# A change to a kernel

A Trainium2 kernel in raw Bass. Each change is traced through the code before it is run; then its result is given, and at the end why.

## The inputs

From the reference program:

~~~python
kernel_name = 'mk_prb_d2_jaxref_r8_1b3f9f'
~~~

The reference program's inputs, by name, type and shape:

~~~text
L0_attn_seq: float32 [4, 256, 256]
L0_attn_w_norm: float32 [256]
L0_attn_w_qkv: float32 [256, 6144]
L0_attn_w_out: float32 [2048, 256]
L0_attn_pm: float32 [2, 32, 16, 64]
L0_ffn_weight: float32 [256, 256]
L0_ffn_bias: float32 [256]
L0_ffn_ln_gamma: float32 [256]
L0_ffn_ln_beta: float32 [256]
L1_attn_w_qkv: float32 [2560, 256]
L1_attn_w_o: float32 [256, 2048]
L1_ffn_w_fc: float32 [1024, 256]
L1_ffn_w_proj: float32 [256, 1024]
~~~

## The kernel

This version passes the check below. Parts that the changes do not touch are left out, as marked.

~~~python
from contextlib import ExitStack
import numpy as np
import concourse.bass as bass
from concourse import mybir
F32 = mybir.dt.float32
F32R = mybir.dt.float32r
BF16 = mybir.dt.bfloat16
ALU = mybir.AluOpType
ACT = mybir.ActivationFunctionType
AX = mybir.AxisListType
P = 128
B, SEQ, DIM = 4, 256, 256
KC = DIM // P
H, DH = 32, 64
HKV = 4
# ... lines 16 to 25 left out
ITS = B * HKV
UNITS = 6
# ... lines 28 to 49 left out
def build(nc, seq, w_qkv0, w_out0, pm, w_ffn0, bias0, w_qkv1, w_o1, w_fc, w_proj, vec, const, out):
    with ExitStack() as ctx:
        def sb(name, shape, dt=F32):
            return ctx.enter_context(nc.sbuf_tensor(name, shape, dt))
        def sem(name):
            return ctx.enter_context(nc.semaphore(name))
        bank = [ctx.enter_context(nc.psum_tensor(f"bank{i}", [P, 512], F32)) for i in range(8)]
# ... lines 57 to 63 left out
        tok = sb("tok", [P, 5, 8])
        fstat = sb("fstat", [P, 8, 12])
        fmv = sb("fmv", [P, 8, 2])
        ffac = sb("ffac", [P, 8, 8])
# ... lines 68 to 70 left out
        wscale = sb("wscale", [P, 4])
# ... lines 72 to 79 left out
        def at(name, offset, shape, dt=F32):
            ends[0] = max(ends[0], offset + 4 * int(np.prod(shape[1:])))
            return nc.alloc_sbuf_tensor_at(name, shape, dt, offset=base + offset)
        K = 1024
        y0 = at("y0", 0, [P, B, 2, DIM])
        qkvT = [at(f"qkvT_{w}", 20 * K * i, [P, KC, QKV1], F32R) for i, w in enumerate(("hi", "lo"))]
        xT = [at(f"xT_{w}", 40 * K + 8 * K * i, [P, KC, B * SEQ], F32R) for i, w in enumerate(("hi", "lo"))]
        fcT = at("fcT", 56 * K, [P, KC, FF], F32R)
        projT = at("projT", 64 * K, [P, FF // P, DIM], F32R)
        woT = [at(f"woT_{w}", 72 * K + 16 * K * i, [P, HC, DIM], F32R) for i, w in enumerate(("hi", "lo"))]
        nat_qkv = at("nat_qkv", 20 * K, [P, KC, QKV1])
        nat_fc = at("nat_fc", 56 * K, [P, KC, FF])
        nat_proj = at("nat_proj", 64 * K, [P, FF // P, DIM])
        nat_o = at("nat_o", 88 * K, [P, HC, DIM])
        wq0T = at("wq0T", 104 * K, [P, HC, DIM])
        wout0 = at("wout0", 120 * K, [P, HC, DIM])
        y1 = at("y1", 104 * K, [P, B, 2, DIM])
        ffn_h = [at(f"ffn_h{t}", k * K, [P, FF]) for t, k in enumerate((112, 116, 128, 132, 104, 108, 112, 116))]
        oT = [at(f"oT_{w}", (148 + 4 * j) * K, [P, 4, SEQ], F32R) for j, w in enumerate(("hi", "lo"))]
        q_hi = [at(f"q_hi{i}", k * K, [P, HG // 2, SEQ], F32R) for i, k in enumerate((168, 104))]
        k_pad = [at(f"k_pad{i}", k * K, [P, HKV, 2, P], F32R) for i, k in enumerate((184, 108))]
        qT = [at(f"qT{i}", 120 * K + 8 * K * i, [P, HG, SEQ], F32R) for i in range(2)]
# ... lines 102 to 106 left out
        yT_full = at("yT_full", 156 * K, [P, B, 512])
        split_hi = at("split_hi", 156 * K, [P, 2, SEQ], F32R)
        split_lo = at("split_lo", 158 * K, [P, 2, 2, SEQ], F32R)
        rope_a = at("rope_a", 164 * K, [P, 2, SEQ])
        rope_b = at("rope_b", 166 * K, [P, 2, SEQ])
        kT = [at(f"kT{i}", k * K, [P, HKV, 2, SEQ], F32R) for i, k in enumerate((172, 140))]
# ... lines 113 to 116 left out
        small = at("small", 149 * K, [P, 4, 2 * H * B])
        m0 = at("m0", 153 * K, [2 * H + 1, DIM])
        gT = at("gT", 154 * K, [2 * H, DIM])
        g0 = at("g0", 155 * K, [P, KC, 2 * H])
        xrT = at("xrT", 172 * K, [P, KC, B * P])
        probT0 = at("probT0", 176 * K, [2 * H + 1, B * P])
        nat_ffn0 = at("nat_ffn0", 178 * K, [P, KC, DIM])
        ffn0T = at("ffn0T", 178 * K, [P, KC, DIM], F32R)
# ... lines 125 to 130 stand in the diff
        ld = {n: sem("ld_" + n) for n in ("x", "cst", "vec", "bias", "pm", "ffn0", "o", "fc", "proj", "rope")}
        ld_wq0 = [sem(f"ld_wq0_{i}") for i in range(WQ0_PIECES)]
        ld_wout = [sem(f"ld_wout_{i}") for i in range(WQ0_PIECES)]
# ... lines 134 to 139 stand in the diff
        y0_done, y1_done = sem("y0_done"), sem("y1_done")
# ... lines 141 to 148 stand in the diff
        s0_full, s0_out = sem("s0_full"), sem("s0_out")
        e_in, e_out, prob0, p0_T, p0_done = sem("e_in"), sem("e_out"), sem("prob0"), sem("p0_T"), sem("p0_done")
        o0_full, o0_added = sem("o0_full"), sem("o0_added")
        y1_T, y1_hi, y1_lo = sem("y1_T"), sem("y1_hi"), sem("y1_lo")
        f_fac, f_fc, f_gelu, f_norm, f_y, f_T, f_hi, f_lo, f_out, f_add = (
            sem("f_" + n) for n in ("fac", "fc", "gelu", "norm", "y", "T", "hi", "lo", "out", "add"))
        full = {6: sem("full6"), 7: sem("full7")}
        out_full, out_added = sem("out_full"), sem("out_added")
        v_zero, pad_zero = sem("v_zero"), sem("pad_zero")
        raw_done, rope_done, split_done = sem("raw_done"), sem("rope_done"), sem("split_done")
        turn_landed = [sem(f"turn_landed{i}") for i in range(2)]
        placed = [sem(f"placed{i}") for i in range(2)]
        s_full, s_max, s_exp, t_full, t_hi, t_lo, pv_done = (sem(n) for n in
                                                             ("s_full", "s_max", "s_exp", "t_full", "t_hi", "t_lo", "pv_done"))
        v_hi, v_done, rs_done, s_norm, o_hi, o_done = sem("v_hi"), sem("v_done"), sem("rs_done"), sem("s_norm"), sem("o_hi"), sem("o_done")
        stored = sem("stored")
        block = ctx.enter_context(nc.Block())
        BANK_O, BANK_OUT = 4, 5
        BANKS_S = (0, 1, 7)
        TILES = 8
        STEPS = TILES + 2
        def of_batch(it):
            return it // HKV, it % HKV
        def fills_at(it, u):
            b, g = of_batch(it)
            if u == 3 and it + 2 < ITS:
                return [("q", it + 2, 0)]
            if u == 0 and it + 1 < ITS:
                return [("q", it + 1, 1)]
            if u == 4 and g == 1 and b + 1 < B:
                return [("k", b + 1)]
            if u == 4 and g == 2 and b + 1 < B:
                return [("v", b + 1)]
            return []
        FILLS_IN = {0: [("k", 0)], 1: [("q", 0, 0)], 3: [("q", 0, 1)], 4: [("v", 0)], 6: [("q", 1, 0)]}
# ... lines 184 to 187 left out
        FILL = ([f for step in sorted(FILLS_IN) for f in FILLS_IN[step]]
# ... lines 189 to 192 left out
        BLOCKS = [f for f in FILL if f[0] in ("q", "k")]
# ... lines 194 to 204 left out
        def emptied(engine, f):
            if f[0] == "v":
                engine.wait_ge(v_done, f[1] + 1)
            else:
                engine.wait_ge(raw_done, BLOCK[f] + 1)
# ... lines 210 to 245 left out
        def _(sp):
            sp.dma_start(pmT[:, :, :, :], pm[:, 0:2, :, :]).then_inc(ld["pm"], 16)
            piece = HC // WQ0_PIECES
            sp.dma_start(x[:, :, :, :], seq.rearrange("b (p e) d -> p b e d", e=2)).then_inc(ld["x"], 16)
            for i in range(WQ0_PIECES):
                own = slice(piece * i, piece * i + piece)
                sp.dma_start(wq0T[:, own, :], w_qkv0[:, own, :]).then_inc(ld_wq0[i], 16)
                if i == 1:
                    sp.dma_start(cst[:, 0:C_QC], const[:, 0:C_QC]).then_inc(ld["cst"], 16)
            sp.dma_start(nat_ffn0[:, :, :], w_ffn0).then_inc(ld["ffn0"], 16)
            sp.dma_start(nat_fc[:, :, :], w_fc).then_inc(ld["fc"], 16)
            for i in range(WQ0_PIECES):
                own = slice(piece * i, piece * i + piece)
                sp.dma_start(wout0[:, own, :], w_out0[:, own, :]).then_inc(ld_wout[i], 16)
            sp.dma_start(nat_proj[:, :, :], w_proj).then_inc(ld["proj"], 16)
            for i, own in enumerate((slice(2048, QKV1), slice(0, 1024))):
                sp.dma_start(nat_qkv[:, :, own], w_qkv1[:, :, own]).then_inc(ld_qkv[i], 16)
            sp.dma_start(cst[:, C_QC:C_ALL], const[:, C_QC:C_ALL]).then_inc(ld["rope"], 16)
            sp.dma_start(nat_qkv[:, :, 1024:2048], w_qkv1[:, :, 1024:2048]).then_inc(ld_qkv[2], 16)
            sp.dma_start(nat_o[:, :, :], w_o1).then_inc(ld["o"], 16)
            rows = out.rearrange("b (p e) d -> p b e d", e=2)
            def turn_halves(n):
                sp.wait_ge(raw_done, n + 1)
                if n >= 2:
                    sp.wait_ge(rope_done, rotated(n - 2))
                for h in range(2):
                    sp.dma_start(turned[h:P:2, n % 2, :], raw[1 - h:P:2, n % 2, :]).then_inc(turn_landed[n % 2], 16)
            def place_heads(n):
                what, *which = BLOCKS[n]
                sp.wait_ge(split_done, n + 1)
                if what == "q":
                    it, half = which
                    if it == 1:
                        sp.wait_ge(f_T, 2 * 4)
                    if it >= 2:
                        sp.wait_ge(s_full, (it - 2) * UNITS + 3 * half + 3)
                else:
                    b = which[0]
                    if b >= 2:
                        sp.wait_ge(s_full, (b - 1) * HKV * UNITS)
                for w in range(2):
                    own = slice(DH * w, DH * w + DH)
                    low = split_lo[own, n % 2, :, :].bitcast(F32)
                    if what == "q":
                        high = q_hi[it % 2][own, 2 * half:2 * half + 2, :].bitcast(F32)
                    else:
                        high = split_hi[own, :, :].bitcast(F32)
                    for s, src in enumerate((high, low)):
                        if what == "q":
                            sp.dma_start(qT[it % 2][DH * s:DH * s + DH, 4 * half + w:4 * half + 4:2, :].bitcast(F32), src).then_inc(placed[n % 2], 16)
                        else:
                            for z in range(2):
                                sp.dma_start(kT[b % 2][DH * z:DH * z + DH, w:HKV:2, s, :].bitcast(F32), src).then_inc(placed[n % 2], 16)
                    if what == "k":
                        for z in range(2):
                            sp.dma_start(k_pad[b % 2][DH * z:DH * z + DH, w:HKV:2, z, :].bitcast(F32), low[:, :, 0:P]).then_inc(placed[n % 2], 16)
            turn_halves(0)
            for n in range(len(BLOCKS)):
                if n + 1 < len(BLOCKS):
                    turn_halves(n + 1)
                place_heads(n)
                if BLOCKS[n][0] == "q" and BLOCKS[n][2] == 1 and BLOCKS[n][1] in (7, 11, 15):
                    b = BLOCKS[n][1] // HKV - 1
# ... lines 309 to 316 stand in the diff
            act.dma_start(m0[2 * H:2 * H + 1, :], bias0.rearrange("(a n) -> a n", a=1)).then_inc(ld["bias"], 16)
            act.wait_ge(blk_done, 1)
            nc.scalar.activation(table_use[:, 0:1], table_use[:, 1:2], ACT.Exp)
            def sign(n, w, out, done):
                act.wait_ge(tern_in, n + 1)
                nc.scalar.activation(out, w, ACT.Sign, bias=neg_magic[:, 0:1]).then_inc(done, 1)
            act.wait_ge(g_full, 1)
            nc.scalar.activation(gT[:, :], bank[6][0:2 * H, 0:DIM], ACT.Copy).then_inc(gT_done, 1)
            act.wait_ge(ld["vec"], 16)
            def turned_x(b):
                return bank[b][:, :].rearrange("p (k t) -> p k t", k=KC)
            def keys_x(b):
                act.wait_ge(yT_in, b + 1)
                for k in range(KC):
                    ins = nc.scalar.activation(xrT[:, k, P * b:P * b + P], turned_x(b)[:, k, P:2 * P], ACT.Identity,
                                               scale=vecs[:, 2, k:k + 1])
                ins.then_inc(xr_done, 1)
            def whole_x(b):
                for k in range(KC):
# ... lines 336 to 341 stand in the diff
            nc.scalar.activation(g0[:, :, :], bank[4][:, 0:P].rearrange("p (k n) -> p k n", k=KC), ACT.Copy).then_inc(g_done, 1)
            keys_x(2)
            keys_x(3)
# ... lines 345 to 354 stand in the diff
            act.wait_ge(m_full, 1)
            nc.scalar.activation(m0[0:2 * H, :], bank[7][0:2 * H, 0:DIM], ACT.Copy).then_inc(m_done, 1)
            def weight_hi(n):
                what, j = W_UNITS[n]
# ... lines 359 to 362 left out
                nat, hi, _ = unit_places(n)
                nc.scalar.activation(hi, nat, ACT.Copy).then_inc(w_hi, 1)
            def weights_hi(first, end):
                for n in range(first, end):
# ... lines 367 to 376 stand in the diff
                for k in range(KC):
                    ins = nc.scalar.activation(xT[0][:, k, SEQ * b:SEQ * b + SEQ].rearrange("p (t e) -> p t e", e=2),
                                               ps[:, k, :, :], ACT.Copy)
                ins.then_inc(y1_hi, 1)
            def empty(fills):
                for f in fills:
                    if f[0] != "v":
# ... lines 384 to 387 left out
                        nc.scalar.activation(raw[:, n % 2, :], ps[:, :], ACT.Copy).then_inc(raw_done, 1)
            def gelu(t):
                act.wait_ge(f_fc, t + 1)
                if t % 2 == 0:
                    act.wait_ge(f_fac, t // 2 + 1)
                for half in range(2):
                    ins = nc.scalar.activation(ffn_h[t][:, 512 * half:512 * half + 512],
                                               bank[2 * (t % 2) + half][:, :], ACT.Gelu, scale=ffac[:, t, 0:1])
                ins.then_inc(f_gelu, 1)
            def hidden_hi(t, half):
                if 0 <= t < TILES:
                    act.wait_ge(f_T, 2 * t + half + 1)
                    nc.scalar.activation(hT[t % 2][0][:, 4 * half:4 * half + 4, :],
                                         hidden_bank(half)[:, :].rearrange("p (k n) -> p k n", k=4),
                                         ACT.Copy).then_inc(f_hi, 1)
            def probs(n):
# ... lines 404 to 406 left out
                first = unit_columns(u).start
                for j in range(heads):
                    own = score_bank(n)[:, wide * j:wide * j + wide]
                    ins = nc.scalar.activation(own, own, ACT.Exp, bias=neg_max[it % 2][:, first + j:first + j + 1],
                                               accum_out=sums[it % 2][:, first + j:first + j + 1])
                ins.then_inc(s_exp, 1)
            def probs_T(n):
# ... lines 414 to 416 left out
                nc.scalar.activation(probT[0][:, n % 4, :], bank[2 + n % 2][:, :], ACT.Copy).then_inc(t_hi, 1)
            def heads_hi(it, i):
                act.wait_ge(pv_done, it * 4 + i + 1)
                nc.scalar.activation(group_place(it, i)[0], group_bank(), ACT.Copy).then_inc(o_hi, 1)
# ... lines 421 to 440 left out
            for step in range(STEPS):
# ... lines 442 to 454 left out
                if step == WCOL_STEP:
                    act.wait_ge(wcol_full, 1)
                    nc.scalar.activation(wcol[:, :], bank[6][:, 0:DIM], ACT.Copy).then_inc(wcol_done, 1)
                if step == WCOL_STEP - 2:
                    act.wait_ge(ld["cst"], 16)
                    act.wait_ge(lo0_done, B)
                    nc.scalar.activation(ones_r[:, :], cst[:, C_ONE:C_ONE + P], ACT.Copy).then_inc(ones_done, 1)
# ... lines 462 to 470 left out
        def _(pool):
# ... lines 472 to 476 left out
            for par in range(2):
                own = v[par][:, :].rearrange("p (n d) -> p n d", d=DH)[:, 0:33:2, :]
                pool.memset(own.bitcast(F32), 0.0).then_inc(v_zero, 1)
            pool.wait_ge(zeroed, 3)
            def pad(i):
                for z in range(2):
                    own = k_pad[i][DH * (1 - z):DH * (1 - z) + DH, :, z, :]
                    pool.memset(own.bitcast(F32), 0.0).then_inc(pad_zero, 1)
# ... lines 485 to 491 left out
            def own(ins, n):
                ins.then_inc(rope_done, 1)
                pool.wait_ge(rope_done, n)
            root(tok[:, 0:1, :], 1)
            root(tok[:, 4:5, :], 2)
# ... lines 497 to 500 left out
            def weights_lo(first, end):
                for n in range(first, end):
                    weight_lo(n)
            def batch_root(b):
                own = slice(2 * b, 2 * b + 2)
                root(tok[:, 0:2, own], b + 3)
                pool.wait_ge(root_out, b + 3)
                pool.tensor_tensor(tok[:, 3, own], tok[:, 3, own], tok[:, 0, own], ALU.mult).then_inc(nb_done, 1)
# ... lines 509 to 512 left out
            ins.then_inc(const_done, 1)
            for b in range(B):
                pool.wait_ge(x_hi, b + 1)
                at = slice(SEQ * b, SEQ * b + SEQ)
                pool.tensor_tensor(xT[1][:, :, at], yT_full[:, b, :].rearrange("p (k t) -> p k t", k=KC),
# ... lines 518 to 530 stand in the diff
            batch_root(3)
            normal1(3)
            made = [0]
            def own_done(ins):
                made[0] += 1
                own(ins, made[0])
            def rope_products(n):
                at = C_KC if BLOCKS[n][0] == "k" else C_QC
                cos, sin = (cst[:, a:a + SEQ].rearrange("p (j t) -> p j t", j=1).to_broadcast([P, 2, SEQ]) for a in (at, at + SEQ))
                whole, half = (t[:, n % 2, :].rearrange("p (j t) -> p j t", j=2) for t in (raw, turned))
# ... lines 541 to 543 left out
                pool.tensor_tensor(rope_a[:, :, :], whole, cos, ALU.mult)
                pool.wait_ge(turn_landed[n % 2], 32 * (n // 2 + 1))
                own_done(pool.tensor_tensor(rope_b[:, :, :], half, sin, ALU.mult))
            def rope_sums(n):
# ... lines 548 to 552 left out
                else:
                    _, it, part = BLOCKS[n]
                    hi = q_hi[it % 2][:, 2 * part:2 * part + 2, :]
                    if it >= 2:
                        pool.wait_ge(s_full, (it - 2) * UNITS + 3 + part)
# ... lines 558 to 563 stand in the diff
            tile_root(0)
            weights_lo(3, 4)
            tile_root(1)
            rope_products(0)
            tile_root(2)
# ... lines 569 to 582 left out
            pool.wait_ge(root_out, TILES + B + 2)
            pad(1)
            rope_products(3)
            rope_sums(3)
            weights_lo(8, 10)
            for n in range(4, len(BLOCKS)):
# ... lines 589 to 594 stand in the diff
            def link(ins):
                count[0] += 1
                ins.then_inc(s_dve, 1)
                dve.wait_ge(s_dve, count[0])
            def ask(dst, src, eps):
                dve.tensor_scalar(dst, src, eps, None, ALU.add).then_inc(root_in, 1)
            def layer_stats(tiles):
                for t in tiles:
                    ins = dve.bn_stats(stats[:, t, :], x[:, t // 2, t % 2, :])
                link(ins)
                for t in tiles:
                    ins = dve.bn_aggr(mv[:, t, :], stats[:, t, :])
                link(ins)
            r, c, ms, rc, f1 = (tok[:, i, :] for i in (0, 1, 2, 0, 4))
            mean, var = mv[:, :, 0], mv[:, :, 1]
# ... lines 610 to 616 left out
            for w, blk in enumerate((blk_k, blk_v)):
                own = blk[:, :].rearrange("p (c n) -> p c n", n=68)
                for s in range(2):
                    rows = slice(DH * s, DH * s + DH)
                    ins = dve.tensor_copy(own[rows, :, 2 * s:2 * s + 2], pmT[rows, :, w, :].rearrange("p j c -> p c j"))
# ... lines 622 to 624 left out
            dve.tensor_scalar(rc, var, 1.0 + EPS_LN, EPS_LN * EPS_LN, ALU.mult, ALU.add).then_inc(root_in, 1)
            link(dve.tensor_scalar(ms, var, EPS_LN, None, ALU.add))
            link(dve.reciprocal(ms, ms))
            link(dve.tensor_tensor(ms, ms, var, ALU.mult))
            link(dve.tensor_scalar(c, ms, EPS_LN, None, ALU.add))
            link(dve.reciprocal(c, c))
            link(dve.tensor_scalar(ms, ms, EPS_RMS, None, ALU.add))
            dve.tensor_tensor(f1, ms, c, ALU.mult).then_inc(root_in, 1)
            dve.wait_ge(root_out, 1)
            for t in range(8):
                ins = dve.tensor_scalar(y0[:, t // 2, t % 2, :], x[:, t // 2, t % 2, :], mean[:, t:t + 1], rc[:, t:t + 1],
                                        ALU.subtract, ALU.mult)
# ... lines 637 to 639 left out
            dve.tensor_reduce(wsum[:, 0:1], nat_ffn0[:, :, :], AX.XY, ALU.add, apply_absolute_value=True).then_inc(sum_in, 1)
            dve.wait_ge(ld["fc"], 16)
            dve.tensor_reduce(wsum[:, 1:2], nat_fc[:, :, :], AX.XY, ALU.add, apply_absolute_value=True).then_inc(sum_in, 1)
            def rounded(w, inverse):
                dve.tensor_scalar(w, w, inverse, MAGIC, ALU.mult, ALU.add).then_inc(tern_in, 1)
            dve.wait_ge(s0_full, 1)
            dve.wait_ge(root_out, 2)
            for b in range(B):
                at = slice(2 * H * b, 2 * H * b + 2 * H)
                ins = dve.tensor_scalar(small[:, 3, at], bank[6][:, at], f1[:, 2 * b + 1:2 * b + 2], DH ** -0.5, ALU.mult, ALU.mult)
            ins.then_inc(s0_out, 1)
            dve.wait_ge(s0_out, 1)
            pair = small[:, :, :].rearrange("p w (n j) -> p w n j", j=2)
            top = small[:, 2, 0:H * B]
            link(dve.tensor_tensor(top, pair[:, 3, :, 0], pair[:, 3, :, 1], ALU.max))
# ... lines 655 to 677 stand in the diff
                return dve.reciprocal(winv[:, n:n + 1], winv[:, n:n + 1])
            dve.wait_ge(sum_out, 2)
            link(weight_scale(1, bank[5][:, 1:2]))
            rounded(nat_fc[:, :, :], winv[:, 1:2])
            def add0(b):
                dve.wait_ge(o0_full, b + 1)
                dve.tensor_tensor(x[:, b, :, :], x[:, b, :, :], out0_bank(b)[:, :].rearrange("p (e n) -> p e n", e=2),
                                  ALU.add).then_inc(o0_added, 1)
            def stats1(b):
                dve.wait_ge(o0_added, b + 1)
                layer_stats((2 * b, 2 * b + 1))
# ... lines 689 to 703 stand in the diff
                for k in range(KC):
                    at = slice(SEQ * b, SEQ * b + SEQ)
                    ins = dve.tensor_tensor(xT[1][:, k, at].rearrange("p (t e) -> p t e", e=2), ps[:, k, :, :],
                                            xT[0][:, k, at].bitcast(F32).rearrange("p (t e) -> p t e", e=2), ALU.subtract)
                ins.then_inc(y1_lo, 1)
            add0(0)
# ... lines 710 to 718 stand in the diff
            dve.wait_ge(scaled, 1)
            def hidden_stats(t):
                dve.wait_ge(f_gelu, t + 1)
                dve.bn_stats(fstat[:, t, 0:6], ffn_h[t][:, 0:512])
                link(dve.bn_stats(fstat[:, t, 6:12], ffn_h[t][:, 512:1024]))
                link(dve.bn_aggr(fmv[:, t, :], fstat[:, t, :]))
# ... lines 725 to 731 stand in the diff
                dve.tensor_scalar(ffac[:, t, 4:5], ffac[:, t, 3:4], fmv[:, t, 0:1], -1.0, ALU.mult, ALU.mult).then_inc(f_norm, 1)
            def hidden_lo(t, half):
                dve.wait_ge(f_hi, 2 * t + half + 1)
                dve.tensor_tensor(hT[t % 2][1][:, 4 * half:4 * half + 4, :], hidden_bank(half)[:, :].rearrange("p (k n) -> p k n", k=4),
                                  hT[t % 2][0][:, 4 * half:4 * half + 4, :].bitcast(F32), ALU.subtract).then_inc(f_lo, 1)
            def ffn_add(t):
                dve.wait_ge(f_out, t + 1)
                part = x[:, t // 2, t % 2, :]
                dve.scalar_tensor_tensor(part, bank[5][:, 0:DIM], ffac[:, t, 3:4], part, ALU.mult, ALU.add).then_inc(f_add, 1)
            def values(b):
                if b < 2:
                    dve.wait_ge(v_zero, b + 1)
                val = filled_by(dve, ("v", b))[:, :].rearrange("p (c g d) -> p c g d", c=2, g=HKV)
# ... lines 745 to 758 left out
            def normalise(n):
                dve.wait_ge(s_exp, n + 1)
                _, heads, _, wide = unit_heads(n % UNITS)
                own = unit_columns(n % UNITS)
                par = n // UNITS % 2
                dve.reciprocal(rsum[par][:, own], sums[par][:, own]).then_inc(rs_done, 1)
                dve.wait_ge(rs_done, n + 1)
                share = rsum[par][:, own].rearrange("p (h k) -> p h k", k=1).to_broadcast([P, heads, wide])
# ... lines 767 to 769 left out
                dve.tensor_tensor(a, e, share, ALU.mult).then_inc(s_norm, 1)
            def probs_lo(n):
                dve.wait_ge(t_hi, n + 1)
                hi, lo = (w[:, n % 4, :] for w in probT)
                dve.tensor_tensor(lo, bank[2 + n % 2][:, :], hi.bitcast(F32), ALU.subtract).then_inc(t_lo, 1)
            def heads_lo(it, i):
                dve.wait_ge(o_hi, it * 4 + i + 1)
                hi, lo = group_place(it, i)
                dve.tensor_tensor(lo, group_bank(), hi.bitcast(F32), ALU.subtract).then_inc(o_done, 1)
            def add_out(b):
                dve.wait_ge(out_full, b + 1)
# ... lines 781 to 795 stand in the diff
                    maxima(n)
                if 1 <= n < N_UNITS + 1:
                    normalise(n - 1)
                if 2 <= n < N_UNITS + 2:
# ... lines 800 to 808 left out
            hidden_scale(1)
            for step in range(1, STEPS):
                t = step - 1
                if t < TILES:
# ... lines 813 to 816 left out
                if t < TILES:
# ... lines 818 to 821 left out
                if step in (1, 2):
                    hidden_scale(step + 1)
                empty(FILLS_IN.get(step, ()))
                for n in SLOTS_AT.get(step, ()):
                    slot(n)
# ... lines 827 to 832 stand in the diff
                for j, a in enumerate(blocks):
                    ins = pe.transpose(ps[:, P * j:P * j + P], a, ident)
                return ins
            ones = cst[:, C_ONE:C_ONE + P]
            def g_products(i):
                pe.wait_ge(ld_wq0[i], 16)
                for c in range(4 * i, 4 * i + 4):
                    ins = pe.matmul(bank[6][0:2 * H, 0:DIM], blk_k[:, 64 * c:64 * c + 64], wq0T[:, c, :], start=c == 0, stop=c == HC - 1)
                if i == WQ0_PIECES - 1:
                    ins.then_inc(g_full, 1)
            def m_products(i):
                pe.wait_ge(ld_wout[i], 16)
                for c in range(4 * i, 4 * i + 4):
                    ins = pe.matmul(bank[7][0:2 * H, 0:DIM], blk_v[:, 64 * c:64 * c + 64], wout0[:, c, :], start=c == 0, stop=c == HC - 1)
                if i == WQ0_PIECES - 1:
                    ins.then_inc(m_full, 1)
# ... lines 849 to 854 left out
            def keep_busy(b, count):
                for _ in range(count):
                    pe.matmul(bank[b][:, :], idle_in[:, 0:P], idle_in[:, :], start=True, stop=True)
# ... lines 858 to 862 left out
            for b in range(B):
# ... lines 864 to 866 left out
                transposes(bank[b], [y0[:, b, e, P * k:P * k + P] for k in range(KC) for e in range(2)]).then_inc(yT_in, 1)
                if b == 1:
                    pe.wait_ge(gT_done, 1)
                    for k in range(KC):
                        ins = pe.transpose(bank[4][:, 2 * H * k:2 * H * k + 2 * H], gT[:, P * k:P * k + P], cst[0:2 * H, C_ID:C_ID + 2 * H])
                    ins.then_inc(g_T, 1)
            m_products(0)
            pe.wait_ge(g_done, 1)
            for b in range(B):
                pe.wait_ge(xr_done, b + 1)
                for k in range(KC):
                    ins = pe.matmul(bank[6][:, 2 * H * b:2 * H * b + 2 * H], xrT[:, k, P * b:P * b + P], g0[:, k, :],
                                    start=k == 0, stop=k == KC - 1)
            ins.then_inc(s0_full, 1)
            sum_up(0, bank[5][:, 0:1])
            sum_up(1, bank[5][:, 1:2])
            m_products(1)
            m_products(2)
            def ffn_0(b):
                if b == 0:
                    pe.wait_ge(tern0, 1)
                    pe.wait_ge(full_done, B)
                if b == 2:
                    pe.wait_ge(tern_in, 2)
                pe.wait_ge(lo0_done, b + 1)
                for e in range(2):
                    for k in range(KC):
                        for s in range(2):
                            col = SEQ * b + P * e
                            pe.matmul(out0_bank(b)[:, DIM * e:DIM * e + DIM], xT[s][:, k, col:col + P], ffn0T[:, k, :],
                                      start=e == 0 and k == 0 and s == 0, stop=False, skip_group_check=True)
            def attention_0(b):
                for e in range(2):
                    p = probT0[:, P * b:P * b + P] if e else cst[0:2 * H + 1, C_EVEN:C_EVEN + P]
                    ins = pe.matmul(out0_bank(b)[:, DIM * e:DIM * e + DIM], p, m0[:, :], start=False, stop=e == 1,
                                    skip_group_check=True)
# ... lines 903 to 908 stand in the diff
                    pe.wait_ge(y1_lo, 2)
# ... lines 910 to 920 stand in the diff
            pe.wait_ge(ld["bias"], 16)
            attention_0(0)
            ffn_0(1)
            attention_0(1)
# ... lines 925 to 929 left out
            sum_up(2, bank[3][:, 0:1])
            def fc(t):
                if t >= 2:
                    pe.wait_ge(f_gelu, t - 1)
                elif t == 0:
# ... lines 935 to 939 left out
                col = SEQ * (t // 2) + t % 2
                for half in range(2):
                    n = 0
                    for k in range(KC):
                        for s in range(2):
                            ins = pe.matmul(bank[2 * (t % 2) + half][:, :], xT[s][:, k, col:col + 2 * P - 1:2],
                                            fcT[:, k, 512 * half:512 * half + 512], start=n == 0, stop=n == 3)
                            n += 1
                ins.then_inc(f_fc, 1)
            def hidden_T(t, half):
                pe.wait_ge(f_gelu, t + 1)
                if t:
                    pe.wait_ge(f_lo, 2 * t + half - 1)
                elif half:
                    pe.wait_ge(y1_lo, 1)
                transposes(hidden_bank(half), [ffn_h[t][:, P * k:P * k + P] for k in range(4 * half, 4 * half + 4)]).then_inc(f_T, 1)
            def proj(t):
                pe.wait_ge(f_lo, 2 * t + 2)
                if t >= 1:
                    pe.wait_ge(f_add, t)
# ... lines 960 to 969 left out
            def column_sums():
                emptied(pe, ("v", 0))
                pe.wait_ge(tern_proj, 2)
                pe.wait_ge(ones_done, 1)
                for c in range(FF // P):
                    ins = pe.matmul(bank[6][:, 0:DIM], ones_r[:, :], projT[:, c, :], start=c == 0, stop=c == FF // P - 1)
                ins.then_inc(wcol_full, 1)
# ... lines 977 to 983 left out
            def project_heads(f, b, cols):
                place = next_place(f)
                if f[1] < HKV:
                    pe.wait_ge(w_lo, W_AT["qkvT", cols // 256] + 1)
                if f == ("k", 0):
                    pe.wait_ge(o0_added, B)
                if f == ("q", 0, 1):
                    pe.wait_ge(y1_lo, B)
                if f == ("q", 1, 0):
                    pe.wait_ge(wcol_done, 1)
# ... lines 994 to 1001 left out
                ins.then_inc(full[place], 1)
            def project_values(f, b):
                place = next_place(f)
# ... lines 1005 to 1015 left out
                ins.then_inc(full[place], 1)
# ... lines 1017 to 1025 left out
            def scores(n):
# ... lines 1027 to 1034 left out
                elif n == 0:
                    pe.wait_ge(f_gelu, TILES - 1)
                elif n == 2:
                    pe.wait_ge(f_lo, 2 * TILES)
# ... lines 1039 to 1052 left out
            def prob_T(n):
# ... lines 1054 to 1056 left out
                elif n == 0:
                    pe.wait_ge(f_gelu, TILES)
                else:
                    pe.wait_ge(f_lo, 2 * TILES)
                transposes(bank[2 + n % 2], [prob[n % 3][:, P * j:P * j + P] for j in range(4)]).then_inc(t_full, 1)
            def heads_out(it, i):
# ... lines 1063 to 1067 left out
                if g == 0 and i == 0:
                    emptied(pe, ("v", b))
                chunks = len(GROUPS[i])
                m, last = 0, 2 * 3 * chunks - 1
                for odd in range(2):
                    for k in range(chunks):
                        for w, s in W:
                            z = 2 * ((2 * g + k) * 2 + w) + 1 - odd
                            if chunks == 1:
                                p = probT[s][:, units[0] % 4, :].rearrange("p (h q) -> p h q", q=P)[:, odd:4:2, :]
                            else:
                                at_unit = units[0] % 4
                                p = probT[s][:, at_unit:at_unit + 2, P * (2 * odd + k):P * (2 * odd + k) + P]
# ... lines 1081 to 1087 stand in the diff
                    if b == 0:
                        pe.wait_ge(f_add, TILES)
                    else:
# ... lines 1091 to 1105 stand in the diff
                    scores(n)
                if 2 <= n < N_UNITS + 2:
                    prob_T(n - 2)
                if group_at(n):
# ... lines 1110 to 1116 stand in the diff
                t = step - 1
                if 0 <= t < TILES:
                    hidden_T(t, 0)
                    hidden_T(t, 1)
                if step < TILES:
                    fc(step)
                if step < B - 1:
                    turn_tokens(step + 1)
                if t >= 1:
                    proj(t - 1)
                fill(FILLS_IN.get(step, ()))
                if step == WCOL_STEP:
                    column_sums()
                for n in SLOTS_AT.get(step, ()):
# ... lines 1131 to 1137 stand in the diff
def laid_out(name, a):
    def by_rows(w):
        return w.reshape(-1, P, w.shape[-1]).transpose(1, 0, 2)
    if name == "L1_attn_w_qkv":
        turned = (H + HKV) * DH
# ... lines 1143 to 1152 left out
def kernel(**inputs):
# ... lines 1154 to 1161 left out
    arrays["vec_dram"] = np.ascontiguousarray(np.stack([np.asarray(inputs[n]).reshape(KC, P) for n in _VECS]).transpose(2, 0, 1))
    args.append(nc.dram_tensor("vec_dram", (P, len(_VECS), KC), F32, kind="ExternalInput").ap())
    arrays["const_dram"] = constants()
    args.append(nc.dram_tensor("const_dram", (P, C_ALL), F32, kind="ExternalInput").ap())
    args.append(nc.dram_tensor("out_0_dram", (B, SEQ, DIM), F32, kind="ExternalOutput").ap())
# ... lines 1167 to 1169 left out
~~~

## The check

Each version is built for the chip and then run in the instruction-level simulator with its race detector on. The run must end, and the outputs must be finite and agree with the reference within bounds. A version can fail by a data race, a semaphore race, a deadlock, NaN or inf, wrong values, a read of memory that it has not written, or a refusal by the build. The simulator fills memory that was never written with NaN and refuses most reads of bytes that still belong to an earlier tile.

## Change 1, to the kernel above

~~~diff
--- before.py
+++ after.py
@@ -125,6 +125,7 @@
         pmT = at("pmT", 184 * K, [P, 2, 2, HC])
         ones_r = at("ones_r", 162 * K, [P, P], F32R)
         wcol = at("wcol", 163 * K, [P, DIM])
+        mean_out = at("mean_out", 204 * K + 512, [P, DIM])
         idle_in = at("idle_in", 136 * K, [P, 512], BF16)
         abs_out = at("abs_out", 164 * K, [P, FF // P * DIM])
         assert base + ends[0] <= nc.sbuf_usable_end, (base, ends[0], nc.sbuf_usable_end)
@@ -134,6 +135,9 @@
         ld_qkv = [sem(f"ld_qkv_{i}") for i in range(3)]
         s_dve = sem("s_dve")
         yT_in, full_done, x_hi, xr_done = sem("yT_in"), sem("full_done"), sem("x_hi"), sem("xr_done")
+        out_last, last_added = sem("out_last"), sem("last_added")
+        BANK_LAST = 6
+        y1_even = sem("y1_even")
         w_hi, w_lo = sem("w_hi"), sem("w_lo")
         root_in, root_out = sem("root_in"), sem("root_out")
         const_done = sem("const_done")
@@ -141,8 +145,8 @@
         sum_in, sum_out, proj_sum, scaled = sem("sum_in"), sem("sum_out"), sem("proj_sum"), sem("scaled")
         tern0, tern_fc, tern_proj = sem("tern0"), sem("tern_fc"), sem("tern_proj")
         lo0_done, idle_ready = sem("lo0_done"), sem("idle_ready")
-        tern_in, nb_done, ones_done, wcol_full, wcol_done, f_mean = (
-            sem(n) for n in ("tern_in", "nb_done", "ones_done", "wcol_full", "wcol_done", "f_mean"))
+        tern_in, nb_done, ones_done, wcol_full, wcol_done, f_share, f_mean = (
+            sem(n) for n in ("tern_in", "nb_done", "ones_done", "wcol_full", "wcol_done", "f_share", "f_mean"))
         zeroed, blk_zero, blk_done = sem("zeroed"), sem("blk_zero"), sem("blk_done")
         gT_done, g_T = sem("gT_done"), sem("g_T")
         g_full, g_done, m_full, m_done = sem("g_full"), sem("g_done"), sem("m_full"), sem("m_done")
@@ -309,8 +313,10 @@
                     sp.wait_ge(out_added, b + 1)
                     sp.dma_start(rows[:, b, :, :], x[:, b, :, :]).then_inc(stored, 16)
             sp.wait_ge(out_added, B)
-            sp.dma_start(rows[:, B - 1, :, :], x[:, B - 1, :, :]).then_inc(stored, 16)
-            sp.wait_ge(stored, 16 * B)
+            sp.dma_start(rows[:, B - 1, 0, :], x[:, B - 1, 0, :]).then_inc(stored, 16)
+            sp.wait_ge(last_added, 1)
+            sp.dma_start(rows[:, B - 1, 1, :], x[:, B - 1, 1, :]).then_inc(stored, 16)
+            sp.wait_ge(stored, 16 * (B + 1))
         @block.scalar
         def _(act):
             act.dma_start(vecs[:, :, :], vec).then_inc(ld["vec"], 16)
@@ -336,6 +342,10 @@
                     ins = nc.scalar.activation(yT_full[:, b, 256 * k:256 * k + 256], turned_x(b)[:, k, :], ACT.Identity,
                                                bias=vecs[:, 1, k:k + 1], scale=vecs[:, 0, k:k + 1])
                 ins.then_inc(full_done, 1)
+            def high_part(b):
+                act.wait_ge(full_done, b + 1)
+                nc.scalar.activation(xT[0][:, :, SEQ * b:SEQ * b + SEQ],
+                                     yT_full[:, b, :].rearrange("p (k t) -> p k t", k=KC), ACT.Copy).then_inc(x_hi, 1)
             keys_x(0)
             keys_x(1)
             act.wait_ge(g_T, 1)
@@ -345,10 +355,14 @@
             whole_x(0)
             whole_x(1)
             whole_x(2)
+            high_part(0)
+            high_part(1)
             act.wait_ge(e_in, 1)
             nc.scalar.activation(small[:, 1, :], small[:, 0, :], ACT.Exp).then_inc(e_out, 1)
             whole_x(3)
             sign(0, nat_ffn0[:, :, :], ffn0T[:, :, :], tern0)
+            high_part(2)
+            high_part(3)
             nc.scalar.activation(table_use[:, 0:1], table_use[:, 1:2], ACT.Gelu)
             act.wait_ge(p0_T, 1)
             nc.scalar.activation(probT0[0:2 * H, :], bank[4][0:2 * H, :], ACT.Copy).then_inc(p0_done, 1)
@@ -367,10 +381,9 @@
                     weight_hi(n)
             def normal1(b):
                 act.wait_ge(nb_done, b + 1)
-                for t in (2 * b, 2 * b + 1):
-                    ins = nc.scalar.activation(y1[:, b, t % 2, :], x[:, b, t % 2, :], ACT.Identity, bias=tok[:, 3, t:t + 1],
-                                               scale=tok[:, 0, t:t + 1])
-                ins.then_inc(y1_done, 1)
+                t = 2 * b
+                nc.scalar.activation(y1[:, b, 0, :], x[:, b, 0, :], ACT.Identity, bias=tok[:, 3, t:t + 1],
+                                     scale=tok[:, 0, t:t + 1]).then_inc(y1_even, 1)
             def tokens_hi(b):
                 act.wait_ge(y1_T, b + 1)
                 ps = y1_bank(b)[:, :].rearrange("p (k e t) -> p k t e", k=KC, e=2)
@@ -518,13 +531,16 @@
                                    xT[0][:, :, at].bitcast(F32), ALU.subtract).then_inc(lo0_done, 1)
             def normal1(b):
                 pool.wait_ge(nb_done, b + 1)
-                for t in (2 * b, 2 * b + 1):
-                    ins = pool.tensor_scalar(y1[:, b, t % 2, :], x[:, b, t % 2, :], tok[:, 0, t:t + 1], tok[:, 3, t:t + 1],
+                for e in range(0 if b >= 2 else 1, 2):
+                    t = 2 * b + e
+                    ins = pool.tensor_scalar(y1[:, b, e, :], x[:, b, e, :], tok[:, 0, t:t + 1], tok[:, 3, t:t + 1],
                                              ALU.mult, ALU.add)
                 ins.then_inc(y1_done, 1)
             weights_lo(0, 1)
             batch_root(0)
+            normal1(0)
             batch_root(1)
+            normal1(1)
             weights_lo(1, 3)
             batch_root(2)
             normal1(2)
@@ -558,6 +574,15 @@
                 pool.tensor_tensor(hi, a, z, ALU.add)
                 own_done(pool.tensor_tensor(a, a, z, ALU.add))
                 pool.tensor_tensor(lo, a, hi.bitcast(F32), ALU.subtract).then_inc(split_done, 1)
+            def mean_part(t):
+                if t == 0:
+                    pool.wait_ge(wcol_done, 1)
+                pool.wait_ge(f_add, t + 1)
+                pool.wait_ge(f_norm, t + 1)
+                part, share = x[:, t // 2, t % 2, :], mean_out[:, :]
+                pool.tensor_scalar(share, wcol[:, :], ffac[:, t, 4:5], None, ALU.mult).then_inc(f_share, 1)
+                pool.wait_ge(f_share, t + 1)
+                pool.tensor_tensor(part, part, share, ALU.add).then_inc(f_mean, 1)
             def tile_root(t):
                 root(ffac[:, t:t + 1, 1:2], t + B + 3)
             pool.wait_ge(ld["rope"], 16)
@@ -589,6 +614,8 @@
                 rope_products(n)
                 rope_sums(n)
                 weights_lo(min(n + 6, len(W_UNITS)), min(n + 7, len(W_UNITS)))
+                if n >= 10 and n % 2 == 0 and n < 10 + 2 * TILES:
+                    mean_part((n - 10) // 2)
         @block.vector
         def _(dve):
             count = [0]
@@ -655,23 +682,16 @@
             for j in range(2):
                 ins = dve.tensor_tensor(pair[:, 0, :, j], pair[:, 3, :, j], top, ALU.subtract)
             ins.then_inc(e_in, 1)
-            def high_part(b):
-                dve.wait_ge(full_done, b + 1)
-                dve.tensor_copy(xT[0][:, :, SEQ * b:SEQ * b + SEQ],
-                                yT_full[:, b, :].rearrange("p (k t) -> p k t", k=KC)).then_inc(x_hi, 1)
             dve.wait_ge(sum_out, 2)
             link(dve.tensor_scalar(winv[:, 0:1], bank[5][:, 0:1], 1.0 / (DIM * DIM), 1e-5, ALU.mult, ALU.add))
             link(dve.reciprocal(winv[:, 0:1], winv[:, 0:1]))
             rounded(nat_ffn0[:, :, :], winv[:, 0:1])
-            high_part(0)
             dve.wait_ge(e_out, 1)
             link(dve.tensor_tensor(top, pair[:, 1, :, 0], pair[:, 1, :, 1], ALU.add))
             link(dve.reciprocal(top, top))
             for j in range(2):
                 ins = dve.tensor_tensor(pair[:, 3, :, j], pair[:, 1, :, j], top, ALU.mult)
             ins.then_inc(prob0, 1)
-            for b in range(1, B):
-                high_part(b)
             def weight_scale(n, ps):
                 link(dve.tensor_scalar(wscale[:, n:n + 1], ps, 1.0 / (DIM * FF), None, ALU.mult))
                 link(dve.tensor_scalar(winv[:, n:n + 1], wscale[:, n:n + 1], EPS_BIT, None, ALU.add))
@@ -689,15 +709,21 @@
                 own = slice(2 * b, 2 * b + 2)
                 link(dve.tensor_scalar(r[:, own], var[:, own], EPS_LN, None, ALU.add))
                 link(dve.reciprocal(ms[:, own], r[:, own]))
-                link(dve.tensor_tensor(ms[:, own], ms[:, own], var[:, own], ALU.mult))
+                for t in (2 * b, 2 * b + 1):
+                    ins = dve.tensor_scalar(ms[:, t:t + 1], ms[:, t:t + 1], var[:, t:t + 1], None, ALU.mult)
+                link(ins)
                 dve.tensor_scalar(tok[:, 3, own], mean[:, own], -1.0, None, ALU.mult)
                 ask(c[:, own], ms[:, own], EPS_BIT)
             def hidden_scale(b):
                 dve.wait_ge(root_out, b + 3)
                 own = slice(2 * b, 2 * b + 2)
                 link(dve.reciprocal(f1[:, own], ms[:, own]))
-                link(dve.tensor_tensor(f1[:, own], f1[:, own], ms[:, own], ALU.mult))
-                dve.scalar_tensor_tensor(ffac[:, own, 0], c[:, own], wscale[:, 1:2], f1[:, own], ALU.mult, ALU.mult).then_inc(f_fac, 1)
+                for t in (2 * b, 2 * b + 1):
+                    ins = dve.tensor_scalar(f1[:, t:t + 1], f1[:, t:t + 1], ms[:, t:t + 1], None, ALU.mult)
+                link(ins)
+                for t in (2 * b, 2 * b + 1):
+                    ins = dve.tensor_scalar(ffac[:, t, 0:1], c[:, t:t + 1], wscale[:, 1:2], f1[:, t:t + 1], ALU.mult, ALU.mult)
+                ins.then_inc(f_fac, 1)
             def tokens_lo(b):
                 dve.wait_ge(y1_hi, b + 1)
                 ps = y1_bank(b)[:, :].rearrange("p (k e t) -> p k t e", k=KC, e=2)
@@ -710,9 +736,9 @@
             stats1(0)
             add0(1)
             stats1(1)
-            hidden_scale(0)
             add0(2)
             tokens_lo(0)
+            hidden_scale(0)
             add0(3)
             dve.wait_ge(sum_out, 3)
             weight_scale(2, bank[3][:, 0:1]).then_inc(scaled, 1)
@@ -725,7 +751,7 @@
                 fm, fv = fmv[:, t, 0:1], fmv[:, t, 1:2]
                 ask(ffac[:, t, 1:2], fv, EPS_BIT)
                 link(dve.reciprocal(ffac[:, t, 2:3], fv))
-                link(dve.tensor_tensor(ffac[:, t, 2:3], ffac[:, t, 2:3], fv, ALU.mult))
+                link(dve.tensor_scalar(ffac[:, t, 2:3], ffac[:, t, 2:3], fv, None, ALU.mult))
             def hidden_factors(t):
                 dve.wait_ge(root_out, t + B + 3)
                 link(dve.tensor_scalar(ffac[:, t, 3:4], ffac[:, t, 1:2], ffac[:, t, 2:3], wscale[:, 2:3], ALU.mult, ALU.mult))
@@ -781,15 +807,7 @@
                 dve.wait_ge(f_mean, 2 * b + 2)
                 dst = x[:, b, :, :]
                 dve.tensor_tensor(dst, dst, bank[BANK_OUT][:, :].rearrange("p (e n) -> p e n", e=2), ALU.add).then_inc(out_added, 1)
-            def mean_part(t):
-                if t == 0:
-                    dve.wait_ge(wcol_done, 1)
-                dve.wait_ge(f_add, t + 1)
-                part = x[:, t // 2, t % 2, :]
-                dve.scalar_tensor_tensor(part, wcol[:, :], ffac[:, t, 4:5], part, ALU.mult, ALU.add).then_inc(f_mean, 1)
             def slot(n):
-                if 6 <= n < 6 + TILES:
-                    mean_part(n - 6)
                 if n % (HKV * UNITS) == UNITS and n > HKV * UNITS:
                     add_out(n // (HKV * UNITS) - 1)
                 if n < N_UNITS:
@@ -827,6 +845,10 @@
             for n in range(sum(map(len, SLOTS_AT.values())), N_UNITS + 3):
                 slot(n)
             add_out(B - 1)
+            dve.wait_ge(out_last, 1)
+            dve.wait_ge(out_added, B)
+            dst = x[:, B - 1, 1, :]
+            dve.tensor_tensor(dst, dst, bank[BANK_LAST][:, DIM:2 * DIM], ALU.add).then_inc(last_added, 1)
         @block.tensor
         def _(pe):
             def transposes(ps, blocks):
@@ -903,6 +925,8 @@
                 ins.then_inc(o0_full, 1)
             def turn_tokens(b):
                 pe.wait_ge(y1_done, b + 1)
+                if b < 2:
+                    pe.wait_ge(y1_even, b + 1)
                 if b == 1:
                     pe.wait_ge(o0_added, 3)
                 if b == 2:
@@ -910,11 +934,11 @@
                 if b == 3:
                     emptied(pe, ("q", 0, 0))
                 transposes(y1_bank(b), [y1[:, b, e, P * k:P * k + P] for k in range(KC) for e in range(2)]).then_inc(y1_T, 1)
+            m_products(3)
             pe.wait_ge(prob0, 1)
             for b in range(B):
                 ins = pe.transpose(bank[4][0:2 * H, P * b:P * b + P], small[:, 3, 2 * H * b:2 * H * b + 2 * H], ident)
             ins.then_inc(p0_T, 1)
-            m_products(3)
             ffn_0(0)
             pe.wait_ge(p0_done, 1)
             pe.wait_ge(m_done, 1)
@@ -1081,7 +1105,7 @@
                             ins = pe.matmul(group_bank(), v[b % 2][:, DH * z:DH * z + P], p, start=m == 0, stop=m == last)
                             m += 1
                 ins.then_inc(pv_done, 1)
-            def project_out(it, half):
+            def project_out(it, half, parts=(0, 1), place=BANK_OUT):
                 b, g = of_batch(it)
                 pe.wait_ge(o_done, it * 4 + 2 + 2 * half)
                 if g == 0 and half == 0:
@@ -1091,15 +1115,16 @@
                         pe.wait_ge(out_added, b)
                 if b == 0:
                     pe.wait_ge(w_lo, W_AT["woT", 2 * g + half] + 1)
-                for e in range(2):
+                for e in parts:
                     for s, w in W:
                         for j in (2 * half, 2 * half + 1):
-                            first = g == 0 and half == 0 and e == 0 and (s, w) == (0, 0) and j == 0
+                            first = place == BANK_LAST or (g == 0 and half == 0 and e == 0)
+                            first = first and (s, w) == (0, 0) and j == 2 * half
                             final = g == HKV - 1 and half == 1 and e == 1 and (s, w) == (0, 1) and j == 3
-                            ins = pe.matmul(bank[BANK_OUT][:, DIM * e:DIM * e + DIM], oT[s][:, j, e:e + 2 * P - 1:2],
+                            ins = pe.matmul(bank[place][:, DIM * e:DIM * e + DIM], oT[s][:, j, e:e + 2 * P - 1:2],
                                             woT[w][:, 4 * g + j, :], start=first, stop=final, skip_group_check=True)
                 if g == HKV - 1 and half == 1:
-                    ins.then_inc(out_full, 1)
+                    ins.then_inc(out_last if place == BANK_LAST else out_full, 1)
             def slot(n):
                 it, u = n // UNITS, n % UNITS
                 if n < N_UNITS:
@@ -1110,7 +1135,9 @@
                     heads_out(*group_at(n))
                 if n < N_UNITS:
                     fill(fills_at(it, u))
-                if it and u in (1, 5):
+                if it == ITS and u == 1:
+                    project_out(it - 1, 0, (0,))
+                elif it and u in (1, 5):
                     project_out(it - 1, u // 5)
             pe.wait_ge(const_done, 1)
             for step in range(STEPS):
@@ -1131,7 +1158,10 @@
                     slot(n)
             for n in range(sum(map(len, SLOTS_AT.values())), N_UNITS + 3):
                 slot(n)
-            project_out(ITS - 1, 1)
+            project_out(ITS - 1, 0, (1,))
+            project_out(ITS - 1, 1, (0,))
+            emptied(pe, FILL[-1])
+            project_out(ITS - 1, 1, (1,), BANK_LAST)
 _INS = ["L0_attn_seq", "L0_attn_w_qkv", "L0_attn_w_out", "L0_attn_pm", "L0_ffn_weight", "L0_ffn_bias",
         "L1_attn_w_qkv", "L1_attn_w_o", "L1_ffn_w_fc", "L1_ffn_w_proj"]
 _VECS = ["L0_ffn_ln_gamma", "L0_ffn_ln_beta", "L0_attn_w_norm"]
~~~

### Trace

1. Hunks in order.
- `mean_out` [P, DIM] fp32 at 204 K + 512.
- New semaphores `out_last`, `last_added`, `y1_even`, `f_share`; `BANK_LAST = 6`.
- SP: the last batch is stored as two DMAs; `stored` is awaited at 16·(B+1).
- ACT: gains `high_part` (`full_done`, `x_hi`, `xT[0]`, `yT_full`), called for 0,1 and then 2,3.
- ACT `normal1`: writes only `y1[:, b, 0, :]` and increments `y1_even`.
- Pool `normal1`: e=1 for b<2, both e for b≥2; new calls for 0 and 1.
- Pool gains `mean_part` (`x`, `mean_out`, `wcol`, `ffac[:, t, 4:5]`), called at block n = 10, 12, … 24.
- DVE: loses `high_part`; `tensor_tensor` becomes `tensor_scalar` in `stats1`, `hidden_scale`, `hidden_stats`; `hidden_scale(0)` moves after `tokens_lo(0)`; loses `mean_part`; gains a final add from `bank[6]`.
- PE: `turn_tokens` waits on `y1_even`; `m_products(3)` moves earlier; `project_out` gains `parts` and `place`; the tail becomes three calls.

2. `stored`: b = 0, 1, 2 give 48, the two new DMAs give 80 = 16·5. The count agrees. The first new DMA reads `x[:, 3, 0, :]` after `out_added` ≥ 4, while the final DVE add writes only `x[:, 3, 1, :]`. These bytes are disjoint, and the second DMA waits on `last_added`.

3. ACT `high_part`. It waits `full_done` ≥ b+1 on its own engine, after `whole_x(b)` in each case. Does it still have a writer-after-reader problem on `xT[0]`? This is the first write of those bytes. The removed DVE waits on `full_done` moved with it. Pool's `x_hi` wait is unchanged. Is there a cycle? `high_part(2)` follows `sign(0)`, which needs `tern_in` 1. DVE's `rounded(nat_ffn0…)` needs `sum_out` 2 from PE's `sum_up`, which comes before `ffn_0`. `ffn_0(b)` waits `lo0_done` b+1, and `ffn_0(0)` needs only b=0. ACT issues `high_part(2)` and `high_part(3)` before its `p0_T` wait, so no cycle forms. ACT writing F32R by Copy is the form `tokens_hi` and `weight_hi` use, `tokens_hi` on the same tensor.

4. `y1_done` counting. Pool now gives all four increments in order 1, 2, 3, 4 for b = 0..3, and ACT gives `y1_even` 1, 2. The ACT call sites are in lines 421 to 440, left out; Pool's old calls for 2 and 3 imply ACT handles 0 and 1. `turn_tokens(b)` waits both for b<2. Pool `normal1(b)` waits `nb_done` b+1, raised by its own `batch_root(b)` just before. ACT reads `x[:, b, 0]` and `tok`, Pool reads `x[:, b, 1]` and `tok`, and they write disjoint halves of `y1`.

5. Does Pool's new write `y1[:, 0, 1, :]` clash with an alias? `y1` is 104 K to 112 K, 2 KiB per batch, over `wq0T`. `nb_done` follows `stats1`, which follows `o0_added` and `o0_full`, later on PE than `g_products`. That chain orders it. `ffn_h[4]` at 104 K is written by `gelu(4)` after `f_fc` 5, which is later on PE than `turn_tokens`.

6. `hidden_scale(0)` after `tokens_lo(0)`. `tokens_lo(0)` needs `y1_hi` 1 ← `y1_T` 1 ← `y1_done` 1 and `y1_even` 1, which need `stats1(0)` only. `gelu(0)` waits `f_fac` 1 and comes after `tokens_hi(0)`, since `fc(0)` needs both parts of `xT`. The new scalar forms: `var[:, t:t+1]`, `ms[:, t:t+1]` and `fv` are [P,1] fp32 in SBUF; `wscale[:, 1:2]` and `f1[:, t:t+1]` share a dtype. The arithmetic is c·wscale·f1 as before. Each pair writes separate columns; the `ms` and `f1` pairs are linked on their last instruction, and the `ffac` pair raises `f_fac` on its last.

7. `m_products(3)` earlier: it waits `ld_wout[3]` and accumulates in `bank[7]`, with `start` only at c = 0. `ffn_0(0)` still follows it, and the `prob0` transposes go to `bank[4]`. The accumulation group is undisturbed.

8. Pool `mean_part`, progress. BLOCKS run k0, q00, q01, q10, q11, q20, q21, q30, q31, k1, q40 (n=10), q41, … `add_out(0)` sits at slot 30 (30 % 24 = 6, 30 > 24) and waits `f_mean` 2, which is n = 12, q50, filled at it=3, u=3, slot 21. `add_out(1)` at slot 54 needs n = 16; `add_out(2)` at slot 78 needs n = 20. All come earlier, so no deadlock appears here.

9. Reuse of `mean_out`: trip t+1's `tensor_scalar` overwrites `share`, which trip t's `tensor_tensor` read, with no wait on `f_mean`. Between them lie two `rope_products` and two `rope_sums`, each with `own_done`, where Pool waits on a later instruction of its own. Every core works on its own 16 partitions in FIFO order, and an instruction completes only when all eight cores finish, so that wait covers the earlier read. The read after write is closed by `f_share`. On space, it ends at 204 K + 512 + 1024 = 210432 bytes above `base`; `base` and the tensors of lines 102 to 106 and 113 to 116 are left out, so neither the total nor an overlap can be formed.

10. Tail accumulation. For it = 15 (b=3, g=3), `bank[5]` gets half 0 e=0 in the slot with `it == ITS`, u=1, then half 0 e=1, then half 1 e=0, which raises `out_full` to 4. `add_out(3)` adds both halves of `bank[5]`. Half 1 e=1 goes to `bank[6][:, 256:512]` with `start` at (0,0), j=2, and the final add reads exactly those columns. The sum is complete. For `BANK_OUT`, `first` is unchanged because half = 0 gives j = 0. DVE reads bank 5 while PE writes bank 6, which are different banks. Is bank 6 free? `emptied(pe, FILL[-1])` covers q(15,1); earlier raw fills are covered by the same counter and the v fills by `heads_out`.

11. The `stop` flag. `final` needs g=3, half=1, e=1, (0,1), j=3. For b=3 that matmul now lands in `bank[6]`, so `bank[6]`'s group closes. The last matmul into `bank[5]` has e=0, so `stop=False`, and batch 3's group in `bank[5]` never receives a stop. DVE then reads `bank[5]` in `add_out(3)`. Is that a read of an open group? The Trainium skill, "PSUM — Partial Sum Buffer", states that the last-matmul flag has no observable effect and that a synchronised read of a partial sum inside a group is allowed; `out_full` on the producing matmul gives that synchronisation. All these matmuls carry `skip_group_check=True`. How the builder treats the unclosed group is not printed.

12. Weighing. No certain fault follows from the printed lines. The riskiest new accesses are the read of the unstopped `bank[5]`, closed by `dve.wait_ge(out_full, b + 1)`, and the reuse of `mean_out`, closed by `own_done` between trips. Space and overlap of `mean_out` rest on lines left out. The forecast is that the version passes.

Verdict before the run: it passes the check (chance of passing: 62 in 100).

### Result

The version passed the check.

## Why change 1 passed

A near version failed with a data race:

~~~text
PsumBankConflict: PSUM bank conflict (core 0): DVE READ(bank5) and the earlier PE WRITE(bank5) both use PSUM bank 5, partitions 0-31, and nothing orders them: the earlier instruction is PE instruction #2773 and engine DVE is only synchronized with PE instructions through #2767.
Prior Instruction I-7016 :  PE Matmult out=[dt.float32@bank5_set+256:[[512, 128], [1, 256]]] in=[dt.float32r@woT_lo_57_set+3840:[[4096, 128], [1, 256]], dt.float32r@oT_hi_73_set+769:[[1024, 128], [2, 128]]] start_tensor_calc=False stop_tensor_calc=True tile_size=(128, 128) tile_position=(0, 0)  update:S[out_part]++1
[cut]
~~~

From that version to this one (the hunks that bear on the fault; one other is left out):

~~~diff
--- before.py
+++ after.py
@@ -136,6 +136,7 @@
         s_dve = sem("s_dve")
         yT_in, full_done, x_hi, xr_done = sem("yT_in"), sem("full_done"), sem("x_hi"), sem("xr_done")
+        out_last, last_added = sem("out_last"), sem("last_added")
+        BANK_LAST = 6
         y1_even = sem("y1_even")
-        out_part, last_added = sem("out_part"), sem("last_added")
         w_hi, w_lo = sem("w_hi"), sem("w_lo")
         root_in, root_out = sem("root_in"), sem("root_out")
@@ -843,9 +845,9 @@
             for n in range(sum(map(len, SLOTS_AT.values())), N_UNITS + 3):
                 slot(n)
-            dve.wait_ge(f_mean, TILES)
-            for e in range(2):
-                dve.wait_ge(out_part, e + 1)
-                dst = x[:, B - 1, e, :]
-                dve.tensor_tensor(dst, dst, bank[BANK_OUT][:, DIM * e:DIM * e + DIM], ALU.add).then_inc(last_added, 1)
+            add_out(B - 1)
+            dve.wait_ge(out_last, 1)
+            dve.wait_ge(out_added, B)
+            dst = x[:, B - 1, 1, :]
+            dve.tensor_tensor(dst, dst, bank[BANK_LAST][:, DIM:2 * DIM], ALU.add).then_inc(last_added, 1)
         @block.tensor
         def _(pe):
@@ -1104,5 +1106,5 @@
                             m += 1
                 ins.then_inc(pv_done, 1)
-            def project_out(it, half, parts=(0, 1)):
+            def project_out(it, half, parts=(0, 1), place=BANK_OUT):
                 b, g = of_batch(it)
                 pe.wait_ge(o_done, it * 4 + 2 + 2 * half)
@@ -1117,12 +1119,11 @@
                     for s, w in W:
                         for j in (2 * half, 2 * half + 1):
-                            first = g == 0 and half == 0 and e == 0 and (s, w) == (0, 0) and j == 0
+                            first = place == BANK_LAST or (g == 0 and half == 0 and e == 0)
+                            first = first and (s, w) == (0, 0) and j == 2 * half
                             final = g == HKV - 1 and half == 1 and e == 1 and (s, w) == (0, 1) and j == 3
-                            ins = pe.matmul(bank[BANK_OUT][:, DIM * e:DIM * e + DIM], oT[s][:, j, e:e + 2 * P - 1:2],
+                            ins = pe.matmul(bank[place][:, DIM * e:DIM * e + DIM], oT[s][:, j, e:e + 2 * P - 1:2],
                                             woT[w][:, 4 * g + j, :], start=first, stop=final, skip_group_check=True)
-                    if it == ITS - 1 and half == 1:
-                        ins.then_inc(out_part, 1)
-                if g == HKV - 1 and half == 1 and b < B - 1:
-                    ins.then_inc(out_full, 1)
+                if g == HKV - 1 and half == 1:
+                    ins.then_inc(out_last if place == BANK_LAST else out_full, 1)
             def slot(n):
                 it, u = n // UNITS, n % UNITS
@@ -1159,5 +1160,7 @@
                 slot(n)
             project_out(ITS - 1, 0, (1,))
-            project_out(ITS - 1, 1)
+            project_out(ITS - 1, 1, (0,))
+            emptied(pe, FILL[-1])
+            project_out(ITS - 1, 1, (1,), BANK_LAST)
 _INS = ["L0_attn_seq", "L0_attn_w_qkv", "L0_attn_w_out", "L0_attn_pm", "L0_ffn_weight", "L0_ffn_bias",
         "L1_attn_w_qkv", "L1_attn_w_o", "L1_ffn_w_fc", "L1_ffn_w_proj"]
~~~

The weakest place is the tail, where DVE adds the first part of batch 3 while PE still works on the last projection. The near version wrote both e halves of `project_out(ITS - 1, 1)` into `bank[BANK_OUT]` and raised `out_part` after each. DVE's first add, on columns 0:256 of bank 5, waited only for `out_part` ≥ 1, while PE went on with the six e=1 matmuls into columns 256:512. The message fits: DVE is synchronized through #2767, and the unordered write is #2773, six later, I-7016 at `bank5_set+256` with `stop_tensor_calc=True` and `out_part`++. The DVE instruction is cut from the message; the count identifies it as that e=0 add, the one DVE read of bank 5 between the waits for `out_part` 1 and 2.

The rule is in the message and in the Trainium skill, "PSUM — Partial Sum Buffer": two engines in one bank and quadrant collide even on disjoint columns, so the guard goes by bank.

This version sends the last six matmuls elsewhere: `project_out(ITS - 1, 1, (1,), BANK_LAST)`. The last write to bank 5 is now the matmul carrying `out_full` 4, which `add_out(3)` awaits with `dve.wait_ge(out_full, b + 1)`. Bank 6 is freed by `emptied(pe, FILL[-1])`, opened with `start` at j=2, and read after `dve.wait_ge(out_last, 1)`. `dve.wait_ge(out_added, B)` orders the two adds into `x[:, 3, 1, :]`. On a chip: not run.

The trace in hindsight. Step 10 decided it: "DVE reads bank 5 while PE writes bank 6", which removes the conflict the near version hit. Step 8 lists `BLOCKS` in a false order at one place: `fills_at` fills k1 at it=1, u=4, before q31 at it=2, u=0, so the run is q30, k1, q31, q40. The indices from n = 10 on, and the step's conclusion, are unaffected. Steps resting on left-out lines include 3 (body of `sum_up`), 4 (ACT's `normal1` calls), 5 (body of `root`, the `g_products` calls), 6 (`fc(0)`'s waits, `gelu(0)`'s place), 8 (part of `FILL` and `BLOCKS`), 9 (`base`, overlap), 10 (body of `next_place`). The trace never named `dve.wait_ge(out_added, B)` as ordering the two adds into `x[:, 3, 1, :]`. The result settles that `mean_out` fits and that build and simulator accept reading bank 5's unstopped group.

To carry over. When a tail is split so that an engine reads part of a PSUM result while PE finishes the rest, check that what the reader awaits shows the last PE write to that bank and quadrant complete; disjoint columns in the same bank and quadrant do not count as separate.
